# A change to a kernel

A Trainium2 kernel in raw Bass. Each change is traced through the code before it is run; then its result is given, and at the end why.

## The inputs

From the reference program:

~~~python
kernel_name = 'mk_gnn_ffn_d2_gnn_r8_2027c5'
~~~

The reference program's inputs, by name, type and shape:

~~~text
x: float32 [1250, 512]
src: int32 [41250]
dst: int32 [41250]
L0_gnn_wc: float32 [512, 512]
L0_gnn_wn: float32 [512, 512]
L0_gnn_bias: float32 [512]
L0_ffn_ln_g: float32 [512]
L0_ffn_ln_b: float32 [512]
L0_ffn_Wq: float32 [512, 512]
L0_ffn_Wk: float32 [512, 512]
L0_ffn_Wv: float32 [512, 512]
L0_ffn_Wo: float32 [512, 512]
L0_ffn_qn_g: float32 [64]
L0_ffn_kn_g: float32 [64]
L0_ffn_gate_W: float32 [512, 8]
L0_ffn_gate_b: float32 [8]
L0_ffn_W1: float32 [8, 512, 256]
L0_ffn_b1: float32 [8, 256]
L0_ffn_W2: float32 [8, 256, 512]
L0_ffn_b2: float32 [8, 512]
L1_gnn_W_self: float32 [512, 512]
L1_gnn_W_neigh: float32 [512, 512]
L1_gnn_bias: float32 [512]
L1_gnn_gamma: float32 [512]
L1_gnn_beta: float32 [512]
L1_ffn_pos_w: float32 [512, 1, 3]
L1_ffn_pos_b: float32 [512]
L1_ffn_qkv_w: float32 [1536, 512]
L1_ffn_qkv_b: float32 [1536]
L1_ffn_wo_w: float32 [512, 512]
L1_ffn_wo_b: float32 [512]
~~~

## The kernel

This version passes the check below. Parts that the changes do not touch are left out, as marked.

~~~python
from contextlib import ExitStack
import concourse.bass as bass
from concourse import mybir
F32 = mybir.dt.float32
F16 = mybir.dt.float16
F32R = mybir.dt.float32r
I32 = mybir.dt.int32
ALU = mybir.AluOpType
ACT = mybir.ActivationFunctionType
AX_X = mybir.AxisListType.X
P = 128
N = 1250
NT = (N + P - 1) // P
NP = NT * P
TAIL = N - (NT - 1) * P
D = 512
KD = D // P
H = 8
DH = D // H
HP = H // 2
# ... lines 21 to 27 stand in the diff
EX = 8
FF = 256
FB = EX * FF // P
EPS = 1e-5
L2_EPS = 1e-12
MASKED = -1e30
TAKEN = -3e38
CH = 320
NCH = NP // CH
BANK = 512
def pieces(n, most=BANK):
    return [(a, min(most, n - a)) for a in range(0, n, most)]
class Stage:
    def __init__(self, nc, m, ctx, name):
        m.stages += 1
        self.nc, self.ctx, self.name = nc, ctx, f"{name}{m.stages}"
    def signals(self, names):
        return [self.ctx.enter_context(self.nc.semaphore(f"{self.name}_{n}")) for n in names.split()]
    def sb(self, name, shape, dt=F32):
        return self.ctx.enter_context(self.nc.sbuf_tensor(f"{self.name}_{name}", shape, dt))
    def psum(self, name, shape):
        return self.ctx.enter_context(self.nc.psum_tensor(f"{self.name}_{name}", shape, F32))
def load_consts(nc, m, io):
    with ExitStack() as ctx:
        s = Stage(nc, m, ctx, "ld")
        (s_zeroed, s_nodes, s_made, s_small) = s.signals(
            "zeroed nodes made small")
        ruler_i = s.sb("ruler_i", [P, NP], I32)
        block = ctx.enter_context(nc.Block())
        @block.sync
        def _(sp):
            x = io["x"]
            sp.wait_ge(s_zeroed, 1)
            sp.dma_start(m.X[0:TAIL, NT - 1, :], x[(NT - 1) * P:N, :]).then_inc(s_nodes, 16)
            for a in (0, 3, 6):
                sp.dma_start(m.X[:, a:a + 3, :], x[a * P:(a + 3) * P, :].rearrange("(t p) d -> p t d", p=P)
                             ).then_inc(s_nodes, 16)
            sp.wait_ge(s_nodes, 64)
        @block.scalar
        def _(act):
            for vec, name in ((m.bias0, "L0_gnn_bias"), (m.bias1, "L1_gnn_bias"), (m.gamma1, "L1_gnn_gamma"),
                              (m.beta1, "L1_gnn_beta"), (m.wo_b, "L1_ffn_wo_b")):
                act.dma_start(vec[:, :], io[name].rearrange("(a d) -> a d", a=1).broadcast_to([P, D])
                              ).then_inc(s_small, 16)
            act.dma_start(m.v_b[:, :], io["L1_ffn_qkv_b"][2 * D:3 * D].rearrange("(a d) -> a d", a=1)
                          .broadcast_to([P, D])).then_inc(s_small, 16)
            act.wait_ge(s_small, 96)
        @block.gpsimd
        def _(pool):
            pool.memset(m.identf[:, :], 0.0).then_inc(s_made, 1)
            pool.memset(m.causal[:, :], 0.0).then_inc(s_made, 1)
            pool.memset(m.padded[:, :], 0.0).then_inc(s_made, 1)
# ... lines 80 to 88 stand in the diff
                               base=0, pattern=[[-1, P]], channel_multiplier=1).then_inc(s_made, 1)
# ... lines 90 to 101 stand in the diff
                if t == 0:
                    dve.wait_ge(s_nodes, 64)
                dve.bn_stats(m.stats[:, t, :], m.X[:, t, :])
def norm_scales(nc, m, twice=False):
    with ExitStack() as ctx:
        s = Stage(nc, m, ctx, "ns")
        (s_step, s_root) = s.signals(
            "step root")
        tmp = s.sb("tmp", [P, 3, NT])
        block = ctx.enter_context(nc.Block())
        @block.scalar
        def _(act):
            act.wait_ge(s_step, NT)
            act.activation(tmp[:, 0, :], m.mv[:, :, 1], ACT.Sqrt, bias=m.eps[:, 0:1]).then_inc(s_root, 1)
            if twice:
                act.wait_ge(s_step, NT + 3)
                act.activation(tmp[:, 2, :], tmp[:, 1, :], ACT.Sqrt, bias=m.eps[:, 0:1]).then_inc(s_root, 1)
        @block.vector
        def _(dve):
            for t in range(NT):
                dve.bn_aggr(m.mv[:, t, :], m.stats[:, t, :]).then_inc(s_step, 1)
            dve.wait_ge(s_root, 1)
            dve.reciprocal(m.scale[:, :], tmp[:, 0, :]).then_inc(s_step, 1)
            n = NT + 1
            dve.wait_ge(s_step, n)
            if twice:
                dve.tensor_tensor(tmp[:, 1, :], m.mv[:, :, 1], m.scale[:, :], ALU.mult).then_inc(s_step, 1)
                dve.wait_ge(s_step, n + 1)
                dve.tensor_tensor(tmp[:, 1, :], tmp[:, 1, :], m.scale[:, :], ALU.mult).then_inc(s_step, 1)
                dve.wait_ge(s_root, 2)
                dve.reciprocal(tmp[:, 2, :], tmp[:, 2, :]).then_inc(s_step, 1)
                dve.wait_ge(s_step, n + 3)
                dve.tensor_tensor(m.scale[:, :], m.scale[:, :], tmp[:, 2, :], ALU.mult).then_inc(s_step, 1)
# ... lines 135 to 138 left out
def count_edges(nc, m, io, ahead):
    with ExitStack() as ctx:
        s = Stage(nc, m, ctx, "ce")
        (s_blank, s_edges, s_cast, s_turned, s_cols, s_onehot, s_used, s_closed, s_drained, s_flipped,
         s_kept, s_tiles, s_plan, s_lined, s_row, s_far) = s.signals(
            "blank edges cast turned cols onehot used closed drained flipped kept tiles plan lined row far")
# ... lines 145 to 162 left out
        block = ctx.enter_context(nc.Block())
# ... lines 164 to 168 left out
        def _(sp):
            sp.wait_ge(s_blank, 1)
            for n, name in enumerate(("src", "dst")):
                e = io[name]
                for g in range(EG):
                    rows = min(P, full - g * P)
# ... lines 175 to 182 left out
        def _(pool):
            pool.iota(tile_i[:, :], [[P, EG]], base=0, channel_multiplier=1).then_inc(s_tiles, 1)
        @block.vector
        def _(dve):
# ... lines 187 to 207 left out
            tiles = tile_f[:, :].unsqueeze(1).broadcast_to([P, NT, EG])
# ... lines 209 to 294 left out
        def _(act):
            for opened in (s_drained, s_kept):
                act.sem_inc(opened, 1)
            with act.Fori(0, NT) as j:
                act.wait_ge(s_closed, j + 1)
                act.activation(m.A[:, bass.ds(j, 1), :], ps_a[:, 0:NP], ACT.Copy,
                               accum_out=m.deg_d[:, bass.ds(j, 1)]).then_inc(s_drained, 1)
            with act.Fori(0, NT) as j:
                act.wait_ge(s_flipped, j + 1)
                act.activation(m.AT[:, bass.ds(j, 1), :], ps_a[:, 0:NP], ACT.Copy,
                               accum_out=m.deg_s[:, bass.ds(j, 1)]).then_inc(s_kept, 1)
# ... lines 306 to 308 left out
        (s_rows, s_high) = s.signals(
            "rows high")
        block = ctx.enter_context(nc.Block())
        @block.scalar
        def _(act):
            for t in range(NT):
                act.activation(xn[:, t, :], m.X[:, t, :], ACT.Identity, bias=m.shift[:, t:t + 1],
                               scale=m.scale[:, t:t + 1]).then_inc(s_rows, 1)
        @block.vector
        def _(dve):
            for t in range(NT):
                dve.wait_ge(s_rows, t + 1)
                dve.tensor_copy(hi[:, t, :], xn[:, t, :]).then_inc(s_high, 1)
        @block.gpsimd
        def _(pool):
            for t in range(NT):
                pool.wait_ge(s_high, t + 1)
                pool.tensor_tensor(lo[:, t, :], xn[:, t, :], hi[:, t, :], ALU.subtract)
# ... lines 327 to 332 left out
        block = ctx.enter_context(nc.Block())
        @block.tensor
        def _(pe):
            with pe.Fori(0, NCH) as c:
                for f in range(KD):
                    pe.wait_ge(s_kept_a if f % 2 else s_kept_v, 2 * c + 1)
                    for t in range(NT):
                        for part in (hi, lo):
                            mm = pe.matmul(ps[:, f, 0:CH], part[:, t, f * P:(f + 1) * P],
                                           adj[:, t, bass.ts(c, CH)],
                                           start=(t == 0 and part is hi), stop=(t == NT - 1 and part is lo))
                    mm.then_inc(s_summed, 1)
        @block.vector
        def _(dve):
            for opened in (s_kept_v,):
                dve.sem_inc(opened, 1)
            with dve.Fori(0, NCH) as c:
                for f in (0, 2):
                    dve.wait_ge(s_summed, KD * c + f + 1)
                    dve.tensor_copy(agg[:, f, bass.ts(c, CH)], ps[:, f, 0:CH]).then_inc(s_kept_v, 1)
        @block.scalar
        def _(act):
            for opened in (s_kept_a,):
                act.sem_inc(opened, 1)
            with act.Fori(0, NCH) as c:
                for f in (1, 3):
                    act.wait_ge(s_summed, KD * c + f + 1)
                    act.copy(agg[:, f, bass.ts(c, CH)], ps[:, f, 0:CH]).then_inc(s_kept_a, 1)
def graph_rows(nc, m, xn, agg, w_own, w_near, deg, bias, affine=None):
    with ExitStack() as ctx:
# ... lines 363 to 373 left out
        inv = s.sb("inv", [P, NT])
        ps_t = s.psum("ps_t", [P, 2, KD, P])
        ps_n = s.psum("ps_n", [P, 2, BANK])
        ps_o = s.psum("ps_o", [P, 2, BANK])
        block = ctx.enter_context(nc.Block())
        @block.gpsimd
        def _(pool):
            with pool.Fori(0, NT // 2) as i:
                for u in range(2):
                    pool.wait_ge(s_free_t, 2 * i + 1)
                    pool.tensor_copy(xs[:, u, :], xn[:, bass.ds(2 * i + u, 1), :]).then_inc(s_rows_in, 1)
        @block.scalar
        def _(act):
            with act.Fori(0, NT // 2) as i:
                for u in range(2):
                    t = 2 * i + u
                    act.wait_ge(s_near_done, 2 * i + 1)
                    act.copy(near[:, u, :, :], agg[:, :, bass.ts(t, P)]).then_inc(s_near_in, 1)
                    if affine:
                        act.wait_ge(s_step, 9 * t + 4)
                        act.activation(sc[:, u, 0:1], mv[:, u, 1:2], ACT.Sqrt, bias=m.eps[:, 0:1]
                                       ).then_inc(s_root, 1)
# ... lines 396 to 419 left out
        def _(dve):
# ... lines 421 to 432 left out
            with dve.Fori(0, NT // 2) as i:
                for u in range(2):
                    t = 2 * i + u
                    hs, x_t = hsum[:, u, :], m.X[:, bass.ds(t, 1), :]
# ... lines 437 to 467 left out
        (s_turned, s_kept) = s.signals(
            "turned kept")
        ps = s.psum("ps", [P, 2, KD, P])
        block = ctx.enter_context(nc.Block())
        work = [(raw, out, b) for raw, out in zip(raws, outs) for b in range(raw.shape[1])]
        @block.tensor
        def _(pe):
            for n, (raw, out, b) in enumerate(work):
                if n >= 2:
                    pe.wait_ge(s_kept, n - 1)
                for k in range(KD):
                    mm = pe.transpose(ps[:, n % 2, k, :], raw[:, b, k * P:(k + 1) * P], m.identf[:, :])
                mm.then_inc(s_turned, 1)
        @block.vector
        def _(dve):
            for n, (raw, out, b) in enumerate(work):
                dve.wait_ge(s_turned, n + 1)
                dve.tensor_copy(out[:, :, b * P:(b + 1) * P], ps[:, n % 2, :, :]).then_inc(s_kept, 1)
def causal_qkv(nc, m, io, QO, KT, V):
    with ExitStack() as ctx:
# ... lines 488 to 501 left out
        ps_t = s.psum("ps_t", [P, 2, KD, P])
# ... lines 503 to 505 left out
        block = ctx.enter_context(nc.Block())
# ... lines 507 to 518 left out
        def _(act):
# ... lines 520 to 523 left out
            with act.Fori(0, NT // 2) as i:
                for u in range(2):
                    t = 2 * i + u
                    act.wait_ge(s_turned, 2 * i + 1)
                    act.activation(hn[:, u, :], m.X[:, bass.ds(t, 1), :], ACT.Identity,
                                   bias=m.shift[:, bass.ds(t, 1)], scale=m.scale[:, bass.ds(t, 1)]
# ... lines 530 to 546 left out
        def _(dve):
# ... lines 548 to 552 left out
            with dve.Fori(0, NT // 2) as i:
                for u in range(2):
# ... lines 555 to 557 left out
                    for k in range(KD):
                        ins = dve.tensor_scalar(ht[:, u, k, :], ps_t[:, u, k, :], gains[:, k:k + 1],
# ... lines 560 to 577 left out
        def _(pool):
            pool.memset(V[:, :, :].rearrange("p t (h c) -> p (t h) c", h=H)[:, :, DH:DH + 1], 1.0)
# ... lines 580 to 607 left out
def attention(nc, m, QO, KT, V, top, ahead=None):
# ... lines 609 to 613 left out
    before = [0]
# ... lines 615 to 617 left out
    with ExitStack() as ctx:
# ... lines 619 to 638 left out
        ps_t = s.psum("ps_t", [P, BANK])
        ps_o = s.psum("ps_o", [P, BANK])
        block = ctx.enter_context(nc.Block())
# ... lines 642 to 668 left out
        def _(pool):
# ... lines 670 to 688 left out
            def subtract(i, n):
# ... lines 690 to 708 left out
        def _(pe):
# ... lines 710 to 722 left out
            def turn(i, n, g):
# ... lines 724 to 761 left out
        def _(act):
            for opened in (s_exp, s_kept) + ((s_rest,) if top else ()):
                act.sem_inc(opened, 1)
            def exponentials(i, n):
                width = place(n)[2] if not top else N
                act.wait_ge(s_maxed, SN * i + n + 1)
                if top:
                    act.wait_ge(s_read, SN * i + n + 2)
                act.wait_ge(s_turned, GN * i + before[max(n - 1, 0)] + 1)
                act.activation(ex[:, n % 2, 0:width], ps_s[n % 2][:, 0:width], ACT.Exp,
                               bias=negm[:, n % 2:n % 2 + 1]).then_inc(s_exp, 1)
# ... lines 773 to 777 left out
            def keep(i, n):
                for g, (a, w) in enumerate(place(n)[3]):
                    act.wait_ge(s_turned, GN * i + before[n] + g + 2)
                    if g == 0:
                        act.wait_ge(s_o_done, SN * i + max(n - 1, 0) + 1)
                    act.copy(pt[:, n % 2, a:a + w], ps_t[:, 0:w]).then_inc(s_kept, 1)
# ... lines 784 to 799 left out
        def _(dve):
            for opened in (s_o_kept,) + ((s_topped, s_read) if top else ()):
                dve.sem_inc(opened, 1)
            def largest(i, n):
# ... lines 804 to 806 left out
                logits = ps_s[n % 2]
                dve.wait_ge(s_scored, count + 2)
                if not top:
                    own = logits[:, t * P:(t + 1) * P]
                    dve.tensor_tensor(own, own, m.causal[:, :], ALU.add).then_inc(s_masked, 1)
                    dve.wait_ge(s_masked, count + 1)
                    dve.wait_ge(s_exp, SN * i + max(n - 1, 0) + 1)
                    dve.tensor_reduce(nm, logits[:, 0:width], AX_X, ALU.max, negate=True).then_inc(s_maxed, 1)
                    return
                dve.sem_inc(s_passed, 1)
                dve.max(m8[:, 0, :], logits[:, 0:N]).then_inc(s_masked, 1)
                dve.wait_ge(s_masked, 2 * count + 1)
                dve.wait_ge(s_rest, SN * i + max(n - 1, 0) + 1)
                dve.tensor_scalar(nm, m8[:, 0, 0:1], -1.0, None, ALU.mult).then_inc(s_maxed, 1)
                dve.wait_ge(s_probs, SN * i + max(n - 1, 0) + 1)
                dve.sem_inc(s_passed, 1)
                dve.match_replace(left[:, n % 2, :], m8[:, 0, :], logits[:, 0:N], TAKEN).then_inc(s_read, 1)
# ... lines 824 to 826 left out
                dve.sem_inc(s_passed, 1)
                dve.max(m8[:, 1, :], left[:, n % 2, :]).then_inc(s_masked, 1)
                dve.wait_ge(s_masked, 2 * count + 2)
                dve.sem_inc(s_passed, 1)
                dve.match_replace(left[:, n % 2, :], m8[:, 1, :], left[:, n % 2, :], TAKEN).then_inc(s_topped, 1)
            def divide(i, n):
# ... lines 833 to 835 left out
                    for h in range(2):
                        dve.wait_ge(s_fetched[h], 64 * i + 64)
                dve.wait_ge(s_o_kept, SN * i + max(n - 1, 0) + 1)
                dve.reciprocal(rsum[:, n % 2:n % 2 + 1], ps_o[:, DH:DH + 1]).then_inc(s_step, 1)
                dve.wait_ge(s_step, SN * i + n + 1)
                dve.tensor_scalar(QO[:, bass.ds(i, 1), t * P + half * DH:t * P + (half + 1) * DH],
                                  ps_o[:, 0:DH], rsum[:, n % 2:n % 2 + 1], None, ALU.mult).then_inc(s_o_kept, 1)
            ahead = 2
            def pair(i, last):
                for n in range(SN):
                    if not last or n + ahead < SN:
                        largest(i, n + ahead)
                    divide(i, n)
# ... lines 849 to 1006 stand in the diff
        (s_small, s_rows, s_turned, s_cols, s_edge, s_mid, s_step) = s.signals(
            "small rows turned cols edge mid step")
        z = s.sb("z", [P, KD, NP + 2])
        zn = s.sb("zn", [P, 2, D])
        taps = s.sb("taps", [P, KD, 4])
        ps_t = s.psum("ps_t", [P, 2, KD, P])
        block = ctx.enter_context(nc.Block())
        @block.sync
        def _(sp):
            sp.dma_start(taps[:, :, 0:3], io["L1_ffn_pos_w"].rearrange("(k p) a c -> p k (a c)", p=P)
                         ).then_inc(s_small, 16)
            sp.dma_start(taps[:, :, 3:4], io["L1_ffn_pos_b"].rearrange("(k p a) -> p k a", p=P, a=1)
                         ).then_inc(s_small, 16)
            sp.wait_ge(s_small, 32)
        @block.tensor
        def _(pe):
            for opened in (s_turned,):
                pe.sem_inc(opened, 1)
            with pe.Fori(0, NT // 2) as i:
                for u in range(2):
                    pe.wait_ge(s_rows, 2 * i + u + 1)
                    pe.wait_ge(s_cols, 2 * i + 1)
                    for k in range(KD):
                        mm = pe.transpose(ps_t[:, u, k, :], zn[:, u, k * P:(k + 1) * P], m.identf[:, :])
                    mm.then_inc(s_turned, 1)
        @block.scalar
        def _(act):
            with act.Fori(0, NT // 2) as i:
                for u in range(2):
                    t = 2 * i + u
                    act.wait_ge(s_turned, 2 * i + 1)
                    act.activation(zn[:, u, :], m.X[:, bass.ds(t, 1), :], ACT.Identity,
                                   bias=m.shift[:, bass.ds(t, 1)], scale=m.scale[:, bass.ds(t, 1)]
                                   ).then_inc(s_rows, 1)
            act.wait_ge(s_small, 32)
            act.wait_ge(s_edge, 2)
            for k in range(KD):
                act.activation(ct[:, k, :], z[:, k, 1:NP + 1], ACT.Identity, scale=taps[:, k, 1:2],
                               bias=taps[:, k, 3:4]).then_inc(s_mid, 1)
        @block.vector
        def _(dve):
            for opened in (s_cols,):
                dve.sem_inc(opened, 1)
            with dve.Fori(0, NT // 2) as i:
                for u in range(2):
                    t = 2 * i + u
                    dve.wait_ge(s_turned, t + 2)
# ... lines 1054 to 1069 left out
        (s_small, s_projected, s_kept, s_cut, s_v_ps, s_v_kept) = s.signals(
            "small projected kept cut v_ps v_kept")
# ... lines 1072 to 1075 left out
        block = ctx.enter_context(nc.Block())
        scale = float(D) ** -0.5
        @block.sync
        def _(sp):
            sp.dma_start(qb[:, :], io["L1_ffn_qkv_b"][0:2 * D].rearrange("(k p) -> p k", p=P)).then_inc(s_small, 16)
            sp.wait_ge(s_small, 16)
        @block.gpsimd
        def _(pool):
            pool.memset(V[:, :, :].rearrange("p t (h c) -> p (t h) c", h=H)[:, :, DH:DH + 1], 1.0)
# ... lines 1085 to 1105 left out
        def _(act):
            with act.Fori(0, NT // 2) as i:
                for u in range(2):
                    t = 2 * i + u
                    act.wait_ge(s_v_ps, 2 * i + 1)
                    act.copy(cs[:, u, :, :], ct[:, :, bass.ts(t, P)]).then_inc(s_cut, 1)
# ... lines 1112 to 1130 left out
def project_out(nc, m, QO, wo, out):
    with ExitStack() as ctx:
        s = Stage(nc, m, ctx, "po")
        (s_rows, s_turned, s_cols, s_ps, s_step, s_final, s_stored) = s.signals(
            "rows turned cols ps step final stored")
        os_ = s.sb("os_", [P, 2, KD, P])
        ot = s.sb("ot", [P, 2, KD, P])
        ps_t = s.psum("ps_t", [P, 2, KD, P])
        ps_x = s.psum("ps_x", [P, 2, BANK])
        block = ctx.enter_context(nc.Block())
        @block.gpsimd
        def _(pool):
            with pool.Fori(0, NT // 2) as i:
                for u in range(2):
                    pool.wait_ge(s_turned, 2 * i + 1)
                    pool.tensor_copy(os_[:, u, :, :], QO[:, :, bass.ts(2 * i + u, P)]).then_inc(s_rows, 1)
        @block.tensor
        def _(pe):
            for opened in (s_turned, s_ps):
                pe.sem_inc(opened, 1)
            with pe.Fori(0, NT // 2) as i:
                for u in range(2):
# ... lines 1153 to 1158 left out
                    pe.wait_ge(s_cols, t + 2)
# ... lines 1160 to 1164 left out
        def _(dve):
            for opened in (s_cols, s_final):
                dve.sem_inc(opened, 1)
            with dve.Fori(0, NT // 2) as i:
                for u in range(2):
                    t = 2 * i + u
                    x_t = m.X[:, bass.ds(t, 1), :]
                    dve.wait_ge(s_turned, t + 2)
                    dve.wait_ge(s_ps, 2 * i + 1)
                    dve.tensor_copy(ot[:, u, :, :], ps_t[:, u, :, :]).then_inc(s_cols, 1)
                    dve.tensor_tensor(x_t, x_t, m.wo_b[:, :].unsqueeze(1), ALU.add).then_inc(s_step, 1)
                    dve.wait_ge(s_step, t + 1)
                    dve.wait_ge(s_ps, t + 2)
                    dve.tensor_tensor(x_t, x_t, ps_x[:, u:u + 1, :], ALU.add).then_inc(s_final, 1)
        @block.sync
        def _(sp):
            for t in range(NT):
                rows = P if t < NT - 1 else TAIL
                sp.wait_ge(s_final, t + 2)
                sp.dma_start(out[t * P:t * P + rows, :], m.X[0:rows, t, :]).then_inc(s_stored, 16)
            sp.wait_ge(s_stored, 16 * NT)
def load(nc, name, pairs):
    with ExitStack() as ctx:
        done = ctx.enter_context(nc.semaphore(f"{name}_loaded"))
        block = ctx.enter_context(nc.Block())
        @block.sync
        def _(sp):
            for dst, src in pairs:
                sp.dma_start(dst, src).then_inc(done, 16)
            sp.wait_ge(done, 16 * len(pairs))
def rows_of(w):
    return w.rearrange("(k p) n -> p k n", p=P)
class Memory:
    def __init__(self, nc, ctx):
        def sb(name, shape, dt=F32):
            return ctx.enter_context(nc.sbuf_tensor(name, shape, dt))
        self.stages = 0
        self.X = sb("X", [P, NT, D])
        self.AT = sb("AT", [P, NT, NP], F16)
        self.identf = sb("identf", [P, P])
        self.ident16 = sb("ident16", [P, P], F16)
# ... lines 1206 to 1212 stand in the diff
        self.mv = sb("mv", [P, NT, 2])
        self.scale = sb("scale", [P, NT])
        self.shift = sb("shift", [P, NT])
        self.deg_s = sb("deg_s", [P, NT])
        self.deg_d = sb("deg_d", [P, NT])
        self.bias0, self.bias1, self.gamma1, self.beta1, self.wo_b, self.v_b = (
            sb(name, [P, D]) for name in ("bias0", "bias1", "gamma1", "beta1", "wo_b", "v_b"))
def build(nc, io, out):
    with ExitStack() as whole, nc.allow_non_contiguous_dma(reason="vectors of a few hundred elements"):
        m = Memory(nc, whole)
        load_consts(nc, m, io)
        with ExitStack() as ctx:
            m.A = ctx.enter_context(nc.sbuf_tensor("A", [P, NT, NP], F16))
            wc = ctx.enter_context(nc.sbuf_tensor("wc", [P, KD, D], F32))
            wn = ctx.enter_context(nc.sbuf_tensor("wn", [P, KD, D], F32))
            w_in = ctx.enter_context(nc.semaphore("g0_in"))
            count_edges(nc, m, io, (w_in, [(wc[:, :, :], rows_of(io["L0_gnn_wc"])),
                                           (wn[:, :, :], rows_of(io["L0_gnn_wn"]))]))
            graph_layer(nc, m, m.A, m.deg_s, wc, wn, m.bias0)
# ... lines 1232 to 1248 stand in the diff
            wn = ctx.enter_context(nc.sbuf_tensor("wn1", [P, KD, D], F32))
            load(nc, "g1", [(raw[:, 0, :, :], rows_of(io["L1_gnn_W_self"])),
                            (raw[:, 1, :, :], rows_of(io["L1_gnn_W_neigh"]))])
            turn_weights(nc, m, [raw[:, 0, :, :], raw[:, 1, :, :]], [ws, wn])
            graph_layer(nc, m, m.AT, m.deg_d, ws, wn, m.bias1, affine=(m.gamma1, m.beta1))
        with ExitStack() as ctx:
            QO = ctx.enter_context(nc.sbuf_tensor("QO1", [P, KD, NP], F32))
            KT = ctx.enter_context(nc.sbuf_tensor("KT1", [P, KD, NP], F32))
            V = ctx.enter_context(nc.sbuf_tensor("V1", [P, NT, H * (DH + 1)], F32))
            wo = ctx.enter_context(nc.sbuf_tensor("wo1", [P, KD, D], F32))
            norm_scales(nc, m)
            with ExitStack() as pre:
                wt = pre.enter_context(nc.sbuf_tensor("wt", [P, KD, 3 * D], F32))
                with ExitStack() as r:
                    raw = r.enter_context(nc.sbuf_tensor("raw_q", [P, 4 * KD, D], F32))
                    load(nc, "f1", [(raw[:, 0:3 * KD, :], rows_of(io["L1_ffn_qkv_w"])),
                                    (raw[:, 3 * KD:4 * KD, :], rows_of(io["L1_ffn_wo_w"]))])
                    turn_weights(nc, m, [raw[:, 0:3 * KD, :], raw[:, 3 * KD:4 * KD, :]], [wt, wo])
                ct = pre.enter_context(nc.sbuf_tensor("ct", [P, KD, NP], F32))
                conv_cols(nc, m, io, ct)
                top_qkv(nc, m, io, ct, wt, QO, KT, V)
            attention(nc, m, QO, KT, V, top=True)
            project_out(nc, m, QO, wo, out)
def graph_layer(nc, m, adj, deg, w_own, w_near, bias, affine=None):
# ... lines 1273 to 1289 left out
def kernel(**inputs):
# ... lines 1291 to 1294 left out
    arrays, io = {}, {}
    for name in _INS:
        a = np.ascontiguousarray(inputs[name])
        arrays[f"in_{name}"] = a
        io[name] = nc.dram_tensor(f"in_{name}", a.shape, mybir.dt.from_np(a.dtype), kind="ExternalInput").ap()
# ... lines 1300 to 1303 left out
~~~

## The check

Each version is built for the chip and then run in the instruction-level simulator with its race detector on. The run must end, and the outputs must be finite and agree with the reference within bounds. A version can fail by a data race, a semaphore race, a deadlock, NaN or inf, wrong values, a read of memory that it has not written, or a refusal by the build. The simulator fills memory that was never written with NaN and refuses most reads of bytes that still belong to an earlier tile.

## Change 1, to the kernel above

~~~diff
--- before.py
+++ after.py
@@ -21,7 +21,7 @@
 NE = 41250
 ET = (NE + P - 1) // P
 EG = (ET + P - 1) // P
-EARLY = 6
+EARLY = 5
 HOTS = 4
 SPAN = 36
 FAR = 4096
@@ -80,9 +80,8 @@
             pool.memset(m.eps[:, 0:1], EPS).then_inc(s_made, 1)
             pool.memset(m.eps[:, 1:2], L2_EPS).then_inc(s_made, 1)
             pool.memset(m.ones[:, :], 1.0).then_inc(s_made, 1)
-            pool.memset(m.sel[:, :, :], 0.0).then_inc(s_made, 1)
             pool.iota(ruler_i[:, :], [[1, NP]], base=0, channel_multiplier=0).then_inc(s_made, 1)
-            pool.wait_ge(s_made, 8)
+            pool.wait_ge(s_made, 7)
             pool.affine_select(out=m.identf[:, :], in_=m.identf[:, :], compare_op=ALU.not_equal, fill=1.0,
                                base=0, pattern=[[-1, P]], channel_multiplier=1).then_inc(s_made, 1)
             pool.affine_select(out=m.causal[:, :], in_=m.causal[:, :], compare_op=ALU.is_ge, fill=MASKED,
@@ -90,12 +89,10 @@
             pool.affine_select(out=m.padded[:, NT - 1:NT], in_=m.padded[:, NT - 1:NT], compare_op=ALU.is_ge,
                                fill=1.0, base=TAIL - 1, pattern=[[0, 1]], channel_multiplier=-1
                                ).then_inc(s_made, 1)
-            pool.affine_select(out=m.sel[:, :, :], in_=m.sel[:, :, :], compare_op=ALU.not_equal, fill=1.0,
-                               base=0, pattern=[[-1, EX], [0, P]], channel_multiplier=1).then_inc(s_made, 1)
         @block.vector
         def _(dve):
             dve.memset(m.X[:, NT - 1, :], 0.0).then_inc(s_zeroed, 1)
-            dve.wait_ge(s_made, 12)
+            dve.wait_ge(s_made, 10)
             dve.tensor_copy(m.ruler[:, :], ruler_i[:, :])
             dve.tensor_copy(m.ident16[:, :], m.identf[:, :])
             for t in range(NT):
@@ -849,158 +846,259 @@
             for n in range(ahead):
                 largest(0, n)
             each_pair(dve, pair)
-def experts(nc, m, io, QO, w1_first, w1_last, w2):
+def experts(nc, m, io, QO, wo, gw, gb, b1, b2, s_early, early_done, w1_first, w1_last, w2):
+    GROUPS = pieces(N)
+    NG = len(GROUPS)
+    HB, XB, HIDS = 4, 3, 3
+    def tiles(G):
+        a, w = GROUPS[G]
+        return range(a // P, (a + w + P - 1) // P)
+    def rows(t):
+        return P if t < NT - 1 else TAIL
+    h_use, x_use = {}, {}
+    for G in range(NG):
+        if G == 0:
+            for k in range(KD):
+                h_use["turn", 0, k] = len(h_use)
+            for f in range(KD):
+                h_use["own", 0, f] = len(h_use)
+        for e in range(EX):
+            for j in range(2):
+                h_use["w1", G, e, j] = len(h_use)
+            if G + 1 < NG:
+                for k in range(2 * e, 2 * e + 2):
+                    if k < KD:
+                        h_use["turn", G + 1, k] = len(h_use)
+                if 2 <= e < 2 + KD:
+                    h_use["own", G + 1, e - 2] = len(h_use)
+    for G in range(NG):
+        for t in tiles(G):
+            x_use["b2", t] = len(x_use)
+        for e in range(EX):
+            for t in tiles(G):
+                x_use[e, t] = len(x_use)
     with ExitStack() as ctx:
         s = Stage(nc, m, ctx, "ex")
-        (s_small, s_w1, s_w2, s_rows, s_turned, s_cols, s_y_ps, s_y_kept, s_logits, s_expd, s_step, s_gate,
-         s_gate_t, s_gate_row, s_spread, s_hid, s_gelu, s_mixed, s_out, s_added) = s.signals(
-            "small w1 w2 rows turned cols y_ps y_kept logits expd step gate gate_t gate_row "
-            "spread hid gelu mixed out added")
-        wo = s.sb("wo", [P, KD, D])
-        gw = s.sb("gw", [P, KD, EX])
-        gb = s.sb("gb", [1, EX])
-        b1 = s.sb("b1", [P, FB])
-        b2 = s.sb("b2", [EX, D])
-        os_ = s.sb("os_", [P, 2, KD, P])
-        ot = s.sb("ot", [P, 2, KD, P])
-        yt = s.sb("yt", [P, 2, KD, P])
-        hid = s.sb("hid", [P, FB, P])
-        g = s.sb("g", [P, 4, EX])
-        gt = s.sb("gt", [EX, P])
-        ps_t = s.psum("ps_t", [P, KD, P])
-        ps_y = s.psum("ps_y", [P, KD, P])
+        (s_w1, s_w2, s_h_ps, s_h_free, s_logits, s_shifted, s_expd, s_step, s_gate, s_gate_t, s_gate_row,
+         s_x_ps, s_x_free, s_w2_read) = s.signals(
+            "w1 w2 h_ps h_free logits shifted expd step gate gate_t gate_row x_ps x_free w2_read")
+        ot = s.sb("ot", [P, KD, BANK])
+        yt = s.sb("yt", [P, 2, KD, BANK])
+        hid = s.sb("hid", [P, HIDS, 2, BANK])
+        g = s.sb("g", [P, NT, EX])
+        gx = s.sb("gx", [P, 2, 4, EX])
+        gs = s.sb("gs", [P, 3, NT])
+        gt = s.sb("gt", [EX, BANK])
+        ps_h = s.psum("ps_h", [P, HB, BANK])
+        ps_x = s.psum("ps_x", [P, XB, BANK])
         ps_g = s.psum("ps_g", [P, BANK])
-        ps_b = s.psum("ps_b", [P, EX, P])
-        ps_h = s.psum("ps_h", [P, 2, 4, P])
-        ps_x = s.psum("ps_x", [P, BANK])
         block = ctx.enter_context(nc.Block())
-        QB = FB // 4
+        def h_bank(u):
+            return ps_h[:, u % HB, :]
+        def x_bank(v):
+            return ps_x[:, v % XB, :]
         @block.sync
         def _(sp):
-            sp.dma_start(wo[:, :, :], io["L0_ffn_Wo"].rearrange("(k p) n -> p k n", p=P)).then_inc(s_small, 16)
-            sp.dma_start(gw[:, :, :], io["L0_ffn_gate_W"].rearrange("(k p) e -> p k e", p=P)).then_inc(s_small, 16)
-            sp.dma_start(gb[:, :], io["L0_ffn_gate_b"].rearrange("(a e) -> a e", a=1)).then_inc(s_small, 16)
-            sp.dma_start(b1[:, :], io["L0_ffn_b1"].rearrange("e (b p) -> p (e b)", p=P)).then_inc(s_small, 16)
-            sp.dma_start(b2[:, :], io["L0_ffn_b2"]).then_inc(s_small, 16)
             for e in range(EARLY, EX):
                 c = (e - EARLY) * FF
                 sp.dma_start(w1_last[:, :, c:c + FF], rows_of(io["L0_ffn_W1"][e])).then_inc(s_w1, 16)
             w2_rows = io["L0_ffn_W2"].rearrange("e (b p) n -> p (e b) n", p=P)
-            for a in range(0, FB, FB // 2):
-                sp.dma_start(w2[:, a:a + FB // 2, :], w2_rows[:, a:a + FB // 2, :]).then_inc(s_w2, 16)
-            sp.wait_ge(s_small, 80)
-        @block.gpsimd
-        def _(pool):
-            with pool.Fori(0, NT // 2) as i:
-                for u in range(2):
-                    t = 2 * i + u
-                    pool.wait_ge(s_turned, 2 * i + 1)
-                    pool.tensor_copy(os_[:, u, :, :], QO[:, :, bass.ts(t, P)]).then_inc(s_rows, 1)
+            for a in range(0, FB, FB // 4):
+                sp.dma_start(w2[:, a:a + FB // 4, :], w2_rows[:, a:a + FB // 4, :]).then_inc(s_w2, 16)
         @block.tensor
         def _(pe):
-            for opened in (s_turned, s_out, s_y_ps, s_gate_t):
-                pe.sem_inc(opened, 1)
-            pe.wait_ge(s_small, 80)
-            with pe.Fori(0, NT // 2) as i:
-                for u in range(2):
-                    t = 2 * i + u
-                    pe.wait_ge(s_rows, t + 1)
-                    pe.wait_ge(s_cols, t + 1)
+            def open_h(u):
+                if u >= HB:
+                    pe.wait_ge(s_h_free, u - HB + 1)
+            def open_x(v):
+                if v >= XB:
+                    pe.wait_ge(s_x_free, v - XB + 1)
+            def turn(G, k):
+                u = h_use["turn", G, k]
+                open_h(u)
+                for r, t in enumerate(tiles(G)):
+                    mm = pe.transpose(h_bank(u)[:, r * P:(r + 1) * P], QO[:, k, t * P:(t + 1) * P], m.identf[:, :])
+                mm.then_inc(s_h_ps, 1)
+            def own(G, f):
+                u = h_use["own", G, f]
+                a, w = GROUPS[G]
+                open_h(u)
+                pe.wait_ge(s_h_free, h_use["turn", G, KD - 1] + 1)
+                for k in range(KD):
+                    mm = pe.matmul(h_bank(u)[:, 0:w], wo[:, k, f * P:(f + 1) * P], ot[:, k, 0:w],
+                                   start=(k == 0), stop=(k == KD - 1))
+                mm.then_inc(s_h_ps, 1)
+            def logits(G):
+                pe.wait_ge(s_h_free, h_use["own", G, KD - 1] + 1)
+                if G:
+                    pe.wait_ge(s_gate_row, G)
+                for r, t in enumerate(tiles(G)):
+                    to = ps_g[0:rows(t), r * EX:(r + 1) * EX]
                     for k in range(KD):
-                        mm = pe.transpose(ps_t[:, k, :], os_[:, u, k, :], m.identf[:, :])
-                    mm.then_inc(s_turned, 1)
-                    pe.wait_ge(s_cols, t + 2)
-                    pe.wait_ge(s_y_kept, t + 1)
-                    for f in range(KD):
-                        for k in range(KD):
-                            mm = pe.matmul(ps_y[:, f, :], wo[:, k, f * P:(f + 1) * P], ot[:, u, k, :],
-                                           start=(k == 0), stop=(k == KD - 1))
-                    mm.then_inc(s_y_ps, 1)
-                    pe.wait_ge(s_y_kept, t + 2)
-                    pe.wait_ge(s_gate_row, t + 1)
+                        pe.matmul(to, yt[:, G % 2, k, r * P:r * P + rows(t)], gw[:, k, :], start=(k == 0), stop=False)
+                    mm = pe.matmul(to, m.ones[0:1, 0:rows(t)], gb[:, :], start=False, stop=True)
+                mm.then_inc(s_logits, 1)
+            def w1(G, e):
+                a, w = GROUPS[G]
+                pe.wait_ge(s_h_free, h_use["own", G, KD - 1] + 1)
+                for j in range(2):
+                    u = h_use["w1", G, e, j]
+                    open_h(u)
+                    c = (2 * e + j) * P
+                    w1_e = w1_first
+                    if e >= EARLY:
+                        w1_e, c = w1_last, c - EARLY * FF
+                        if G == 0 and j == 0:
+                            pe.wait_ge(s_w1, 16 * (EX - EARLY))
                     for k in range(KD):
-                        pe.matmul(ps_g[:, 0:EX], yt[:, u, k, :], gw[:, k, :], start=(k == 0), stop=False)
-                    pe.matmul(ps_g[:, 0:EX], m.ones[0:1, :], gb[:, :], start=False, stop=True).then_inc(s_logits, 1)
-                    for q in range(QB):
-                        pe.wait_ge(s_gelu, 4 * (QB * t) + 4 * max(q - 1, 0) + 1)
-                        for b in range(4):
-                            f = 4 * q + b
-                            early = f * P < EARLY * FF
-                            w1, c = (w1_first, f * P) if early else (w1_last, f * P - EARLY * FF)
-                            if not early and f * P == EARLY * FF:
-                                pe.wait_ge(s_w1, 16 * (EX - EARLY))
-                            for k in range(KD):
-                                mm = pe.matmul(ps_h[:, q % 2, b, :], w1[:, k, c:c + P], yt[:, u, k, :],
-                                               start=(k == 0), stop=(k == KD - 1))
-                        mm.then_inc(s_hid, 1)
-                    pe.wait_ge(s_gate, t + 1)
-                    pe.transpose(ps_g[0:EX, P:2 * P], g[:, 3, :], m.identf[:, :]).then_inc(s_gate_t, 1)
-                    pe.wait_ge(s_gate_row, t + 2)
-                    for e in range(EX):
-                        mm = pe.matmul(ps_b[:, e, :], m.sel[:, e, :], gt[:, :], start=True, stop=True)
-                    mm.then_inc(s_spread, 1)
-                    pe.wait_ge(s_added, t + 1)
-                    pe.matmul(ps_x[:, :], gt[:, :], b2[:, :], start=True, stop=False)
-                    pe.wait_ge(s_w2, 32)
-                    for q in range(QB):
-                        pe.wait_ge(s_mixed, QB * t + q + 1)
-                        for b in range(4):
-                            f = 4 * q + b
-                            mm = pe.matmul(ps_x[:, :], hid[:, f, :], w2[:, f, :], start=False, stop=(f == FB - 1))
-                    mm.then_inc(s_out, 1)
+                        mm = pe.matmul(h_bank(u)[:, 0:w], w1_e[:, k, c:c + P], yt[:, G % 2, k, 0:w],
+                                       start=(k == 0), stop=(k == KD - 1))
+                    mm.then_inc(s_h_ps, 1)
+            def gate_turn(G):
+                pe.wait_ge(s_gate, G + 1)
+                for r, t in enumerate(tiles(G)):
+                    mm = pe.transpose(ps_g[0:EX, r * P:r * P + rows(t)], g[0:rows(t), t, :],
+                                      m.identf[0:rows(t), 0:rows(t)])
+                mm.then_inc(s_gate_t, 1)
+            def add_b2(G):
+                pe.wait_ge(s_gate_row, G + 1)
+                for r, t in enumerate(tiles(G)):
+                    v = x_use["b2", t]
+                    open_x(v)
+                    pe.matmul(x_bank(v)[0:rows(t), :], gt[:, r * P:r * P + rows(t)], b2[:, :], start=True, stop=True
+                              ).then_inc(s_x_ps, 1)
+            def w2_of(G, e):
+                if G == 0 and e == 0:
+                    pe.wait_ge(s_w2, 64)
+                pe.wait_ge(s_h_free, h_use["w1", G, e, 1] + 1)
+                for r, t in enumerate(tiles(G)):
+                    v = x_use[e, t]
+                    open_x(v)
+                    for j in range(2):
+                        mm = pe.matmul(x_bank(v)[0:rows(t), :], hid[:, (EX * G + e) % HIDS, j, r * P:r * P + rows(t)],
+                                       w2[:, 2 * e + j, :], start=(j == 0), stop=(j == 1))
+                    mm.then_inc(s_x_ps, 1)
+            pe.wait_ge(s_early, early_done)
+            for k in range(KD):
+                turn(0, k)
+            for f in range(KD):
+                own(0, f)
+            logits(0)
+            for G in range(NG):
+                for e in range(EX):
+                    w1(G, e)
+                    if G + 1 < NG:
+                        for k in range(2 * e, 2 * e + 2):
+                            if k < KD:
+                                turn(G + 1, k)
+                        if 2 <= e < 2 + KD:
+                            own(G + 1, e - 2)
+                    if e == 0:
+                        if G:
+                            w2_of(G - 1, EX - 1)
+                        gate_turn(G)
+                    else:
+                        if e == 1:
+                            add_b2(G)
+                        w2_of(G, e - 1)
+                    if e == 6 and G + 1 < NG:
+                        logits(G + 1)
+            w2_of(NG - 1, EX - 1)
         @block.scalar
         def _(act):
-            for opened in (s_y_kept, s_gelu):
-                act.sem_inc(opened, 1)
-            act.wait_ge(s_small, 80)
-            with act.Fori(0, NT // 2) as i:
-                for u in range(2):
-                    t = 2 * i + u
-                    act.wait_ge(s_y_ps, t + 2)
-                    act.copy(yt[:, u, :, :], ps_y[:, :, :]).then_inc(s_y_kept, 1)
-                    act.wait_ge(s_step, 3 * t + 1)
-                    act.activation(g[:, 0, :], ps_g[:, 0:EX], ACT.Exp, bias=g[:, 1, 0:1],
-                                   accum_out=g[:, 1, 1:2]).then_inc(s_expd, 1)
-                    act.wait_ge(s_out, t + 1)
-                    for q in range(QB):
-                        act.wait_ge(s_hid, QB * t + q + 1)
-                        for b in range(4):
-                            f = 4 * q + b
-                            act.activation(hid[:, f, :], ps_h[:, q % 2, b, :], ACT.Gelu_apprx_tanh,
-                                           bias=b1[:, f:f + 1]).then_inc(s_gelu, 1)
+            def keep(G, u, to):
+                w = GROUPS[G][1]
+                act.wait_ge(s_h_ps, u + 1)
+                act.copy(to[:, 0:w], h_bank(u)[:, 0:w]).then_inc(s_h_free, 1)
+            def keep_turned(G, k):
+                keep(G, h_use["turn", G, k], ot[:, k, :])
+            def keep_own(G, f):
+                if G >= 2:
+                    act.wait_ge(s_h_ps, h_use["w1", G - 2, EX - 1, 1] + 1)
+                keep(G, h_use["own", G, f], yt[:, G % 2, f, :])
+            def exponentials(G):
+                nr = len(tiles(G))
+                act.wait_ge(s_shifted, G + 1)
+                act.activation(gx[:, 1, 0:nr, :], gx[:, 0, 0:nr, :], ACT.Exp).then_inc(s_expd, 1)
+            def gelu(G, e):
+                w = GROUPS[G][1]
+                n = EX * G + e
+                if n >= HIDS:
+                    G0, e0 = divmod(n - HIDS, EX)
+                    act.wait_ge(s_x_ps, x_use[e0, tiles(G0)[-1]] + 1)
+                for j in range(2):
+                    u = h_use["w1", G, e, j]
+                    f = 2 * e + j
+                    act.wait_ge(s_h_ps, u + 1)
+                    act.activation(hid[:, n % HIDS, j, 0:w], h_bank(u)[:, 0:w], ACT.Gelu_apprx_tanh,
+                                   bias=b1[:, f:f + 1]).then_inc(s_h_free, 1)
+            act.wait_ge(s_early, early_done)
+            for k in range(KD):
+                keep_turned(0, k)
+            for f in range(KD):
+                keep_own(0, f)
+            exponentials(0)
+            for G in range(NG):
+                for e in range(EX):
+                    gelu(G, e)
+                    if G + 1 < NG:
+                        for k in range(2 * e, 2 * e + 2):
+                            if k < KD:
+                                keep_turned(G + 1, k)
+                        if 2 <= e < 2 + KD:
+                            keep_own(G + 1, e - 2)
+                if G + 1 < NG:
+                    exponentials(G + 1)
         @block.vector
         def _(dve):
-            for opened in (s_cols, s_gate_row, s_added):
-                dve.sem_inc(opened, 1)
-            with dve.Fori(0, NT // 2) as i:
-                for u in range(2):
-                    t = 2 * i + u
-                    dve.wait_ge(s_turned, t + 2)
-                    dve.wait_ge(s_y_ps, 2 * i + 1)
-                    dve.tensor_copy(ot[:, u, :, :], ps_t[:, :, :]).then_inc(s_cols, 1)
-                    dve.wait_ge(s_logits, t + 1)
-                    dve.tensor_reduce(g[:, 1, 0:1], ps_g[:, 0:EX], AX_X, ALU.max, negate=True).then_inc(s_step, 1)
-                    dve.wait_ge(s_expd, t + 1)
-                    dve.reciprocal(g[:, 1, 2:3], g[:, 1, 1:2]).then_inc(s_step, 1)
-                    dve.wait_ge(s_step, 3 * t + 2)
-                    dve.wait_ge(s_gate_t, t + 1)
-                    dve.tensor_scalar(g[:, 3, :], g[:, 0, :], g[:, 1, 2:3], None, ALU.mult).then_inc(s_gate, 1)
-                    dve.wait_ge(s_gate_t, t + 2)
-                    dve.wait_ge(s_out, t + 1)
-                    dve.tensor_copy(gt[:, :], ps_g[0:EX, P:2 * P]).then_inc(s_gate_row, 1)
-                    dve.wait_ge(s_spread, t + 1)
-                    for q in range(QB):
-                        dve.wait_ge(s_gelu, 4 * (QB * t) + 4 * q + 4 + 1)
-                        for e in range(2):
-                            h2 = hid[:, 4 * q + 2 * e:4 * q + 2 * e + 2, :]
-                            ins = dve.tensor_tensor(h2, h2, ps_b[:, 2 * q + e, :].unsqueeze(1).broadcast_to([P, 2, P]),
-                                                    ALU.mult)
-                        ins.then_inc(s_mixed, 1)
-                    dve.wait_ge(s_out, t + 2)
-                    x_t = m.X[:, bass.ds(t, 1), :]
-                    dve.tensor_tensor(x_t, x_t, ps_x[:, :].unsqueeze(1), ALU.add).then_inc(s_added, 1)
-                    dve.wait_ge(s_added, t + 2)
-                    dve.bn_stats(m.stats[:, bass.ds(t, 1), :], x_t).then_inc(s_step, 1)
+            def gates(G):
+                ts = tiles(G)
+                nr, t0 = len(ts), ts[0]
+                top = P if G < NG - 1 else TAIL
+                lg = ps_g[:, 0:nr * EX].rearrange("p (r e) -> p r e", r=nr)
+                most, total, inv = (gs[:, n, t0:t0 + nr] for n in range(3))
+                dve.wait_ge(s_logits, G + 1)
+                dve.tensor_reduce(most, lg, AX_X, ALU.max).then_inc(s_step, 1)
+                dve.wait_ge(s_step, 4 * G + 1)
+                dve.tensor_tensor(gx[:, 0, 0:nr, :], lg, most.unsqueeze(2).broadcast_to([P, nr, EX]), ALU.subtract
+                                  ).then_inc(s_shifted, 1)
+                dve.wait_ge(s_expd, G + 1)
+                dve.tensor_reduce(total, gx[:, 1, 0:nr, :], AX_X, ALU.add).then_inc(s_step, 1)
+                dve.wait_ge(s_step, 4 * G + 2)
+                dve.reciprocal(inv, total).then_inc(s_step, 1)
+                dve.wait_ge(s_step, 4 * G + 3)
+                dve.tensor_tensor(g[:, t0:t0 + nr, :], gx[:, 1, 0:nr, :], inv.unsqueeze(2).broadcast_to([P, nr, EX]),
+                                  ALU.mult).then_inc(s_gate, 1)
+            def gate_rows(G):
+                w = GROUPS[G][1]
+                dve.wait_ge(s_gate_t, G + 1)
+                if G:
+                    dve.wait_ge(s_x_ps, x_use["b2", tiles(G - 1)[-1]] + 1)
+                dve.tensor_copy(gt[:, 0:w], ps_g[0:EX, 0:w]).then_inc(s_gate_row, 1)
+            def add(G, e):
+                for t in tiles(G):
+                    n = rows(t)
+                    x_t = m.X[0:n, t, :]
+                    v = x_use[e, t]
+                    dve.wait_ge(s_x_ps, v + 1)
+                    if e == "b2":
+                        dve.tensor_tensor(x_t, x_t, x_bank(v)[0:n, :], ALU.add).then_inc(s_x_free, 1)
+                    else:
+                        dve.wait_ge(s_x_free, v - len(tiles(G)) + 1)
+                        dve.scalar_tensor_tensor(out=x_t, in0=x_bank(v)[0:n, :], scalar=g[0:n, t, e:e + 1], in1=x_t,
+                                                 op0=ALU.mult, op1=ALU.add).then_inc(s_x_free, 1)
+            for G in range(NG):
+                if G == 0:
+                    gates(0)
+                gate_rows(G)
+                add(G, "b2")
+                for e in range(EX):
+                    add(G, e)
+                    if e == 5 and G + 1 < NG:
+                        gates(G + 1)
+                dve.wait_ge(s_x_free, x_use[EX - 1, tiles(G)[-1]] + 1)
+                for t in tiles(G):
+                    dve.bn_stats(m.stats[:, t, :], m.X[:, t, :])
 def conv_cols(nc, m, io, ct):
     with ExitStack() as ctx:
         s = Stage(nc, m, ctx, "cv")
@@ -1206,7 +1304,6 @@
         self.ruler = sb("ruler", [P, NP], F16)
         self.causal = sb("causal", [P, P])
         self.ones = sb("ones", [P, P])
-        self.sel = sb("sel", [EX, EX, P])
         self.padded = sb("padded", [P, NT])
         self.eps = sb("eps", [P, 2])
         self.stats = sb("stats", [P, NT, 6])
@@ -1232,17 +1329,27 @@
         with ExitStack() as ctx:
             QO = ctx.enter_context(nc.sbuf_tensor("QO", [P, KD, NP], F32))
             w1_first = ctx.enter_context(nc.sbuf_tensor("w1_first", [P, KD, EARLY * FF], F32))
+            wo = ctx.enter_context(nc.sbuf_tensor("wo0", [P, KD, D], F32))
+            gw = ctx.enter_context(nc.sbuf_tensor("gw", [P, KD, EX], F32))
+            gb = ctx.enter_context(nc.sbuf_tensor("gb", [1, EX], F32))
+            b1 = ctx.enter_context(nc.sbuf_tensor("b1", [P, FB], F32))
+            b2 = ctx.enter_context(nc.sbuf_tensor("b2", [EX, D], F32))
             w1_in = ctx.enter_context(nc.semaphore("w1_in"))
+            early = [(wo[:, :, :], rows_of(io["L0_ffn_Wo"])),
+                     (gw[:, :, :], io["L0_ffn_gate_W"].rearrange("(k p) e -> p k e", p=P)),
+                     (gb[:, :], io["L0_ffn_gate_b"].rearrange("(a e) -> a e", a=1)),
+                     (b1[:, :], io["L0_ffn_b1"].rearrange("e (b p) -> p (e b)", p=P)),
+                     (b2[:, :], io["L0_ffn_b2"])]
+            early += [(w1_first[:, :, e * FF:(e + 1) * FF], rows_of(io["L0_ffn_W1"][e])) for e in range(EARLY)]
             with ExitStack() as att:
                 KT = att.enter_context(nc.sbuf_tensor("KT", [P, KD, NP], F32))
                 V = att.enter_context(nc.sbuf_tensor("V", [P, NT, H * (DH + 1)], F32))
                 norm_scales(nc, m, twice=True)
                 causal_qkv(nc, m, io, QO, KT, V)
-                attention(nc, m, QO, KT, V, top=False, ahead=(w1_in, [
-                    (w1_first[:, :, e * FF:(e + 1) * FF], rows_of(io["L0_ffn_W1"][e])) for e in range(EARLY)]))
+                attention(nc, m, QO, KT, V, top=False, ahead=(w1_in, early))
             w1_last = ctx.enter_context(nc.sbuf_tensor("w1_last", [P, KD, (EX - EARLY) * FF], F32))
             w2 = ctx.enter_context(nc.sbuf_tensor("w2", [P, FB, D], F32))
-            experts(nc, m, io, QO, w1_first, w1_last, w2)
+            experts(nc, m, io, QO, wo, gw, gb, b1, b2, w1_in, 16 * len(early), w1_first, w1_last, w2)
         with ExitStack() as ctx:
             raw = ctx.enter_context(nc.sbuf_tensor("raw_g", [P, 2, KD, D], F32))
             ws = ctx.enter_context(nc.sbuf_tensor("ws", [P, KD, D], F32))
~~~

### Trace

1. Inventory of the hunks, in order.
 - `EARLY` goes from 6 to 5. It sets the widths of `w1_first` and `w1_last`.
 - `load_consts`: the `m.sel` memset and its select go, and the `s_made` waits become 7 and 10.
 - `experts` is rewritten over column groups. SBUF: `ot`, `yt`, `hid`, `g`, `gx`, `gs`, `gt`. PSUM: `ps_h` 4 banks, `ps_x` 3, `ps_g` 1. There are 14 semaphores, and the Pool block is gone.
 - `Memory` drops `sel`.
 - `build`: `wo`, `gw`, `gb`, `b1`, `b2` are allocated before attention and loaded through `ahead`. `experts` receives `w1_in` and `16 * len(early)`.

2. Constants. Increments before the first Pool wait: identf, causal, padded, two eps, ones, iota, so 7. Three selects follow, so 10. Both waits match. `m.sel` was read only by the removed spread matmul.

3. Groups. `pieces(1250)` gives (0,512), (512,512), (1024,226), so NG = 3. Tiles are 0..3, 4..7 and 8..9, and TAIL is 98. PSUM is 4+3+1 = 8 banks, exactly the eight that exist.

4. Space in `experts`. The permanent buffers come to 63,248 bytes. QO 20,480, w1_first 20,480, wo 8,192, small ones 2,272, w1_last 12,288 and w2 32,768 add 96,480. The stage adds 39,608. The total is 199,336, well under about 208 KiB. During attention the growth is 10,464 - 4,096 - 4,096 = 2,272 bytes; its own buffers are partly left out, so no total is formed.

5. Are the early weights loaded before use? `early` has 5 + 5 = 10 pairs, so `early_done` is 160. PE and ACT both open with `wait_ge(s_early, early_done)`, and no other engine reads these buffers. How attention issues the pairs is left out. `w1` at e = 5 takes c = 1280 - 1280 = 0 after `s_w1` reaches 48, from three loads. `w2_of` waits for 64, from four loads. All match.

6. The `ps_h` ring. `h_use` gives turn 0..3, own 4..7, then w1(0,0) at 8, 9, turn(1,0), turn(1,1) at 10, 11, and so on. PE issues `w1`, `turn`, `own` in that order, and ACT drains `gelu`, `keep_turned`, `keep_own` in the same order. `open_h(8)` waits for `s_h_free` 5, meaning user 4 has left the bank. The last group has no further turns or owns on either side. The ring is consistent.

7. Can ACT overwrite `ot` while `own` of the earlier group reads it? `keep_turned(1, 0)` waits for its own turn's `s_h_ps`. That turn follows own(0,3) on PE, and the Trainium skill's TensorE page says MATMULs complete in program order. `yt` half 0 is rewritten for G = 2 only after w1(0,7,1), by the explicit wait in `keep_own`. Both close.

8. `hid` has three slots. `gelu` n = 3 waits for the last tile of w2 n = 0 through `s_x_ps`. `w2_of` waits for the second GELU through `s_h_free`. Closed.

9. The `ps_x` ring. PE order is b2 tiles, then e = 0..7, with e = 7 issued in the next group's e = 0 step, before that group's `add_b2`. DVE adds in the same order. `open_x(3)` waits for `s_x_free` 1. The DVE self-wait `v - len(tiles(G)) + 1` covers the previous addition to the same `x_t`. Operands: one PSUM input, one SBUF input, and a `[n, 1]` scalar from `g`, which is legal for VectorE.

10. `ps_g` for group 0. `logits(0)` writes columns 0..31 for four tiles; each accumulation finishes before the next starts, so the start flags do no harm. `gates(0)` reads them after `s_logits` 1. `gate_turn(0)` overwrites after `s_gate` 1, which depends on both reads. In group 2, partitions 98..127 of columns 8..15 keep finite values from logits(1), and `g[0:rows(t), ...]` excludes those rows. Reuse by the next logits is held by `wait_ge(s_gate_row, G)`. No unwritten read appears.

11. `s_step` in `gates`, G = 0. The increments are: `dve.tensor_reduce(most, lg, AX_X, ALU.max).then_inc(s_step, 1)` gives 1 and `wait_ge(s_step, 4 * G + 1)` needs 1. The `total` reduction gives 2, and the wait needs 2. `dve.reciprocal(inv, total)` gives 3, and the wait needs 3. The subtract increments `s_shifted` and the final multiply increments `s_gate`. So group 0 passes and leaves `s_step` at 3.

12. Does a fourth increment arrive before group 1? The waits use a stride of 4. The other DVE work is `gate_rows` (`s_gate_row`), `add` (`s_x_free`), and `dve.bn_stats(m.stats[:, t, :], m.X[:, t, :])`, which carries no increment and comes after `gates(1)` anyway. PE increments `s_h_ps`, `s_logits`, `s_gate_t`, `s_x_ps`; ACT increments `s_h_free` and `s_expd`; SP increments `s_w1` and `s_w2`. No engine pre-increments `s_step`, and the block is fully printed. `s_w2_read` is unused too.

13. G = 1 by hand. DVE calls `gates(1)` after add(0,5). `s_logits` 2 is reachable: PE issues logits(1) in step e = 6 after w2_of(0,5), whose banks DVE has been freeing. The max then brings `s_step` to 4. The next line waits for `4 * 1 + 1` = 5. The only later sources of increments are on DVE itself, behind this wait.

14. What stalls with it. `s_shifted` stays at 1, so ACT stops at `wait_ge(s_shifted, 2)` in exponentials(1). PE in w2_of(0,6) fills three banks of `ps_x` and waits at the fourth tile for a `s_x_free` that DVE no longer gives. Nothing breaks the cycle.

15. Would the order itself deadlock apart from the count? exponentials(1) follows gelu(0,7), which needs w1(0,7), and PE issues that before w2_of(0,6). The order is sound; only the count fails.

16. Weighing. Rings, loads, PSUM and operands hold up to this point, and no race or bad read precedes it in group 0. The hang in `gates(1)` is certain on every schedule: three increments per group against a wait stride of four. The forecast is a deadlock in the second group, with DVE waiting for `s_step` 5 while it stands at 4.

Verdict before the run: it deadlocks (chance of passing: 2 in 100).

### Result

The version deadlocked.

~~~text
DeadlockException: Deadlock detected!
simulate(): machine quiescent with 18 timeline(s) still parked — deadlock:
  Core 0: DVE waits for an instruction of its own.
  The program has branches, so an instruction said to be still to come may never run.
  Core 0: DVE is stuck at I-5038 (TensorTensor, kernel.py:1063): ex12_step (Sem178) is 4 and must be >= 5. DVE I-5040 (TensorReduce, kernel.py:1066) would add 1, but comes 1 instruction after this wait, on the same engine; 4 more instructions would add to it.
  Core 0: PE is stuck at I-4342 (Matmult, kernel.py:978): ex12_x_free (Sem183) is 28 and must be >= 29. DVE I-5047 (TensorScalarPtr, kernel.py:1088) would ad
~~~

## Trying a fix

Steps 11 to 13 found it. DVE's I-5038 is the subtract in `gates(1)`: `ex12_step` is 4 against 5, three increments per group against stride 4. PE's 28 against 29 follows; the message is cut there. The three waits need stride 3; another increment would serve nothing.

~~~diff
--- before.py
+++ after.py
@@ -1060,12 +1060,12 @@
                 dve.wait_ge(s_logits, G + 1)
                 dve.tensor_reduce(most, lg, AX_X, ALU.max).then_inc(s_step, 1)
-                dve.wait_ge(s_step, 4 * G + 1)
+                dve.wait_ge(s_step, 3 * G + 1)
                 dve.tensor_tensor(gx[:, 0, 0:nr, :], lg, most.unsqueeze(2).broadcast_to([P, nr, EX]), ALU.subtract
                                   ).then_inc(s_shifted, 1)
                 dve.wait_ge(s_expd, G + 1)
                 dve.tensor_reduce(total, gx[:, 1, 0:nr, :], AX_X, ALU.add).then_inc(s_step, 1)
-                dve.wait_ge(s_step, 4 * G + 2)
+                dve.wait_ge(s_step, 3 * G + 2)
                 dve.reciprocal(inv, total).then_inc(s_step, 1)
-                dve.wait_ge(s_step, 4 * G + 3)
+                dve.wait_ge(s_step, 3 * G + 3)
                 dve.tensor_tensor(g[:, t0:t0 + nr, :], gx[:, 1, 0:nr, :], inv.unsqueeze(2).broadcast_to([P, nr, EX]),
                                   ALU.mult).then_inc(s_gate, 1)
~~~

The waits become 1, 2, 3, then 4, 5, 6, then 7, 8, 9, exactly the counts after the max, the sum and the reciprocal of each group. No space or instruction is added. `exponentials(1)` then gets `s_shifted` 2, and its inputs do not depend on the banks PE waits for. The risk is a fault first reached in group 1 or the short group 2, such as a ring wait or the padded rows; those counts agree on paper. Chance of passing: 88 in 100.

The patched version passed the check.

The run confirms that all three groups finish, with values inside the bounds and no race reported. The later ring waits and the short group, which the forecast left as risks, hold too. The patch cures the fault. It adds no order beyond what the reads of `most`, `total` and `inv` need, and keeps the whole change. A simulator pass settles nothing about the chip.

## Why change 1 failed

The rule comes from the code's own count: where a wait is to cover an increment of its own trip in every trip, its stride must equal the increments that one trip gives. Before the change the stride was three, in `3 * t + 1` and `3 * t + 2`, and the max reduction, the reciprocal and `bn_stats` gave three. A chip would hang too (not run): the Trainium skill's page on debugging hangs names an unsatisfiable semaphore wait as a cause.

The trace in hindsight. The forecast was right, and steps 11 to 13 decided it. Step 14 also matches the message, which shows PE at `ex12_x_free` 28 against 29. Step 15 held as well: with the count mended, the patched version ran to its end. Step 4 left the attention total open and step 5 left the issue of the early loads open, because lines are left out. The build and the patched version's pass settle both as far as the check goes. The trace named no second fault, and the run showed none.

To carry over. When a rewritten loop body has semaphore waits of the form stride times trip plus offset, count the increments of that semaphore in one whole trip and test the second trip, since in trip zero the stride drops out.
